# A change to a kernel

A Trainium2 kernel in raw Bass. Each change is traced through the code before it is run; then its result is given, and at the end why.

## The inputs

The reference program's inputs, by name, type and shape:

~~~text
x: float32 [2, 1024, 2048]
ctx_4096: float32 [2, 2048, 2048]
L0_xattn_x1_scale: float32 [1]
L0_xattn_x1_zp: float32 [1]
L0_xattn_x2_scale: float32 [1]
L0_xattn_x2_zp: float32 [1]
L0_ffn_weight_q3: int8 [131072, 12]
L0_ffn_weight_norm: float32 [131072, 1]
L0_ffn_bias: float32 [2048]
~~~

## The kernel

This version passes the check below. Parts that the changes do not touch are left out, as marked.

~~~python
import concourse.bass as bass
from concourse import mybir
from contextlib import ExitStack
P = 128
B, M, D = 2, 1024, 2048
N = 512
NC = D // N
T = D // P
RT = M // P
NT = B * RT
I = 4
G = NT // I
H1 = B * NC * RT // I
GROUP = 32
BYTES = D * 3 // 8
BP = BYTES // P
EPS = 1e-5
RSQRT_SEED = float(0x5F3759DF)
# ... lines 19 to 27 stand in the diff
    ALU = mybir.AluOpType
    ACT = mybir.ActivationFunctionType
    AX = mybir.AxisListType
    x_rows = x.rearrange("b m n -> (b m) n")
    out_rows = out.rearrange("b m n -> (b m) n")
    x1_rows = nc.dram_tensor("x1_scratch", [NT * P, D], fp32, kind="Internal").ap()
    stack = ExitStack()
    with stack:
        def sb(name, shape, dt):
            return stack.enter_context(nc.sbuf_tensor(name, shape, dt))
        def sem(name):
            return stack.enter_context(nc.semaphore(name))
        W = sb("W", [P, NC, 2, T, N], fp16)
        u2 = W[:, 1]
        def u1T_rows(b, r, half):
            rows_ = W[:, NC - 1 - b].rearrange("p a t n -> p (a t n)")
            if half is None:
# ... lines 45 to 54 stand in the diff
        x_q = quant[:, D:2 * D]
# ... lines 56 to 75 stand in the diff
        ident_f = sb("ident_f", [P, P], fp32)
# ... lines 77 to 83 stand in the diff
        bn_g = sb("bn_g", [P, I, NC * 6], fp32)
        mv_x = sb("mv_x", [P, 2, 2], fp32)
        mv_1 = sb("mv_1", [P, I, 2], fp32)
        small = sb("small", [P, 8, I], fp32)
        rowsum = sb("rowsum", [P, NT], fp32)
        rowadd = sb("rowadd", [P, NT], fp32)
        acc = [stack.enter_context(nc.psum_tensor(f"acc{i}", [P, N], fp32)) for i in range(I)]
        tpA = stack.enter_context(nc.psum_tensor("tpA", [P, 2 * N], fp16))
        tpB = stack.enter_context(nc.psum_tensor("tpB", [P, 2 * N], fp16))
# ... lines 93 to 106 stand in the diff
        ident_clear = sem("ident_clear")
        gmax_ready = sem("gmax_ready")
        drv_link = sem("drv_link")
        drv_ready = sem("drv_ready")
        amax_ready = sem("amax_ready")
        wscale_link = sem("wscale_link")
        ctx_rounded = sem("ctx_rounded")
        u2_ready = sem("u2_ready")
# ... lines 115 to 126 stand in the diff
        tile_done = sem("tile_done")
        stats_done = sem("stats_done")
        rowadd_link = sem("rowadd_link")
        ystat_link = sem("ystat_link")
        yh_ready = sem("yh_ready")
        y_ready = sem("y_ready")
        yl_ready = sem("yl_ready")
        yT_done = sem("yT_done")
        yT_ready = sem("yT_ready")
# ... lines 136 to 141 left out
        word_link = sem("word_link")
# ... lines 143 to 145 left out
        wl_ready = sem("wl_ready")
        block = stack.enter_context(nc.Block())
        def tiles_before(h, i):
            return I * h + i + 1
        @block.sync
# ... lines 151 to 167 stand in the diff
                    n, c = RT * (s // NC) + I * j + i, s % NC
                    src = x_rows[n * P:(n + 1) * P, c * N:(c + 1) * N]
                else:
                    g, c = (h - H1) // NC, (h - H1) % NC
                    src = x1_rows[(I * g + i) * P:(I * g + i + 1) * P, c * N:(c + 1) * N]
                if h > 0:
                    sp.wait_ge(stored[i], 16 * h)
                    if h <= H1:
                        sp.wait_ge(stats_done, tiles_before(h - 1, i))
                sp.dma_start(resid[:, i], src).then_inc(resid_loaded[i], 16)
            def load_ahead(h, i):
                if i == 0:
                    load_resid(h, 3)
                elif h + 1 < H1 + G * NC:
                    load_resid(h + 1, i - 1)
            def store_x1(h, i):
                s, j = h // 2, h % 2
# ... lines 185 to 197 stand in the diff
                else:
                    sp.wait_ge(code_link, 16 * c)
                sp.dma_start(bytes_in, wq_chunks[:, bass.ds(c * NC, NC), :]).then_inc(bytes_loaded, 16)
# ... lines 201 to 248 stand in the diff
                    sp.wait_ge(tile_done, h * I + (i + 1))
                    sp.dma_start(out_rows[bass.ds((g * I + i) * P, P), bass.ds(c * N, N)], resid[:, i]).then_inc(stored[i], 16)
# ... lines 251 to 254 left out
                    else:
                        n, cc, j, hh = g * I + (i - 1), c + 1, i - 1, h + 1
# ... lines 257 to 264 stand in the diff
            step2(0, NC - 1, True, False)
            with sp.Fori(1, G - 1) as g:
                with sp.Fori(0, NC - 1) as c:
# ... lines 268 to 275 left out
        def _(pool):
            pool.memset(ones_h[:, :], 1.0).then_inc(const_set, 1)
# ... lines 278 to 282 left out
                                   pattern=[[-1, P]], channel_multiplier=1).then_inc(const_set, 1)
            pool.wait_ge(amax_ready, 1)
# ... lines 285 to 310 stand in the diff
                    act.wait_ge(u1T_done, m * 2 + (a + 1))
# ... lines 312 to 320 stand in the diff
                act.wait_ge(wscale_link, 5)
                act.activation(scaled, psC[:, :], ACT.Copy, scale=wscale).then_inc(scaled_ready, 1)
                for w, (bank, half) in enumerate(((tpB, 0), (tpW, 1))):
                    act.activation(words[:, w].bitcast(fp32), bank[:, half * N:(half + 1) * N], ACT.Copy,
                                   scale=65536.0).then_inc(top_ready, 1)
            def weights_high(n, c, t, src):
                act.wait_ge(wf_ready, n + 1)
# ... lines 328 to 388 stand in the diff
                transposed_y(i, i, 0)
                transposed_y(i, i, 1)
            act.wait_ge(acc_ready, I * H1)
            def next_group(g):
                y_high(g + 1, 0)
                for i in range(I):
                    act.wait_ge(acc_ready, g * (I * NC) + (I * (H1 + NC - 1) + i + 1))
# ... lines 396 to 408 left out
        def _(dve):
            TS, TT, STT = nc.vector.tensor_scalar, nc.vector.tensor_tensor, nc.vector.scalar_tensor_tensor
            def rsqrt(n, signal, base):
                v, y, t = small[:, 0, 0:n], small[:, 1, 0:n], small[:, 2, 0:n]
                TS(y.bitcast(i32), v.bitcast(i32), -0.5, RSQRT_SEED, ALU.mult, ALU.add).then_inc(signal, 1)
                for k in range(NEWTON):
# ... lines 415 to 417 left out
                    STT(t, t, -0.5, v, ALU.mult, ALU.mult).then_inc(signal, 1)
                    dve.wait_ge(signal, base + (3 * k + 3))
                    STT(y, t, 1.5, y, ALU.add, ALU.mult).then_inc(signal, 1)
                dve.wait_ge(signal, base + (3 * NEWTON + 1))
            def x_stats(pair):
                base = pair * XL
# ... lines 424 to 432 stand in the diff
                for a in range(2):
                    last = nc.vector.bn_aggr(mv_x[:, a, :], bn_x[:, a].rearrange("p c k -> p (c k)"))
                last.then_inc(xstat_link, 1)
                dve.wait_ge(xstat_link, base + 2)
                TT(small[:, 0, 0:2], mv_x[:, :, 1], small[:, 4, 0:2], ALU.add).then_inc(xstat_link, 1)
                dve.wait_ge(xstat_link, base + 3)
                rsqrt(2, xstat_link, base + 3)
                TS(small[:, 5, 0:2], small[:, 1, 0:2], inv1, None, ALU.mult).then_inc(xstat_link, 1)
                dve.wait_ge(xstat_link, base + (5 + 3 * NEWTON))
                TT(small[:, 3, 0:2], mv_x[:, :, 0], small[:, 5, 0:2], ALU.mult).then_inc(xstat_link, 1)
                dve.wait_ge(xstat_link, base + (6 + 3 * NEWTON))
                TS(small[:, 6, 0:2], small[:, 3, 0:2], -1.0, par[:, 1:2], ALU.mult, ALU.add).then_inc(xstat_link, 1)
            def take_x(pair, slot):
                m = pair * 2 + slot
# ... lines 447 to 453 stand in the diff
                if s >= 2:
                    dve.wait_ge(acc_ready, RT * (s - 1))
# ... lines 456 to 463 stand in the diff
                   ALU.add).then_inc(col_link, 1)
# ... lines 465 to 479 stand in the diff
                nc.vector.bn_stats(bn_1[:, n, c, :], resid[:, i]).then_inc(stats_done, 1)
            def y_stats(g):
                base = g * YL
                if isinstance(g, int) and g == 0:
                    dve.wait_ge(stats_done, RT * NC)
                    dve.wait_ge(x_rounded, NT)
# ... lines 486 to 491 left out
                for i in range(I):
                    last = nc.vector.bn_aggr(mv_1[:, i, :], bn_g[:, i, :])
# ... lines 494 to 498 left out
                TT(small[:, 3, :], mv_1[:, :, 0], small[:, 1, :], ALU.mult).then_inc(ystat_link, 1)
                nc.vector.tensor_copy(small[:, 5, :], small[:, 1, :]).then_inc(ystat_link, 1)
                dve.wait_ge(ystat_link, base + (6 + 3 * NEWTON))
                TS(small[:, 6, :], small[:, 3, :], -1.0, None, ALU.mult).then_inc(ystat_link, 1)
                dve.wait_ge(ystat_link, base + YL)
# ... lines 504 to 514 stand in the diff
                    dve.wait_ge(normsT_done, c)
                nc.vector.tensor_copy(
                    norms_2[:, :, :].rearrange("p o (k two) -> p (o k) two", two=2),
                    norms_in[:, :, :].rearrange("p o k -> p (o k)").unsqueeze(2).to_broadcast(
                        [P, NC * D // GROUP, 2])).then_inc(norms2_ready, 1)
# ... lines 520 to 544 left out
            def weights_unit2(c, u):
# ... lines 546 to 549 left out
                for k in range(2):
                    last = TS(codes2[:, a, k], words[:, word], 3 * (t + k), 7, ALU.logical_shift_right, ALU.bitwise_and)
# ... lines 552 to 566 left out
            for c_, z_ in ((c1, par[:, 1:2]), (c2, par[:, 3:4])):
                link(TS(c_, z_, 0.0, 255.0, ALU.max, ALU.min))
                link(TS(c_, c_, ROUND, None, ALU.add))
                link(TS(c_, c_, ROUND, None, ALU.subtract))
            TT(d2, c2, par[:, 3:4], ALU.subtract)
# ... lines 572 to 640 stand in the diff
                else:
# ... lines 642 to 647 stand in the diff
                    TS(wexp.bitcast(i32), wexp.bitcast(i32), 0x7F800000, None, ALU.bitwise_and).then_inc(wscale_link, 1)
                    dve.wait_ge(wscale_link, 2)
                    nc.vector.reciprocal(wscale, wexp).then_inc(wscale_link, 1)
                    dve.wait_ge(wscale_link, 3)
# ... lines 652 to 658 stand in the diff
            def residual(h, i, n, c):
                dve.wait_ge(resid_loaded[i], h * 16 + 16)
# ... lines 661 to 667 stand in the diff
                h = g * NC + c + H1
# ... lines 669 to 708 left out
        def _(pe):
            def transpose_x(pair, slot):
                m = pair * 2 + slot
                pe.wait_ge(u1_ready, m + 1)
                for a in range(2):
                    if not (isinstance(m, int) and m == 0):
                        pe.wait_ge(u1T_ready, m * 2 + (a - 1))
                    for t in range(T // 2):
                        k = a * T // 2 + t
                        last = nc.tensor.transpose(tp[a][:, t * P:(t + 1) * P],
                                                   rows[:, slot, k * P:(k + 1) * P], ident_h[:, :])
                    last.then_inc(u1T_done, 1)
            def transpose_y(y):
# ... lines 722 to 732 stand in the diff
                pe.wait_ge(norms2_ready, c + 1)
                for o in range(NC):
                    last = nc.tensor.transpose(psC[:, o * P:(o + 1) * P], norms_2[:, o, :], ident_f[:, :])
                last.then_inc(normsT_done, 1)
                pe.wait_ge(bytesh_ready, c + 1)
                for k in range(BP):
                    bank, half = ((tpA, 0), (tpA, 1), (tpB, 0), (tpB, 1), (tpW, 0), (tpW, 1))[k]
                    for o in range(NC):
# ... lines 741 to 765 stand in the diff
                pe.wait_ge(tile_done, h * I + (i + 1 - I))
                for t in range(T):
                    yh, yl = yT[:, i, 0, t, :], yT[:, i, 1, t, :]
                    wh, wl = W[:, c, 0, t, :], W[:, c, 1, t, :]
                    nc.tensor.matmul(acc[i][:, :], yh, wh, start=(t == 0), stop=False)
                    nc.tensor.matmul(acc[i][:, :], yh, wl, start=False, stop=False)
# ... lines 772 to 804 stand in the diff
                    with pe.Fori(0, 2) as j:
                        step(j)
# ... lines 807 to 850 left out
~~~

## The check

Each version is built for the chip and then run in the instruction-level simulator with its race detector on. The run must end, and the outputs must be finite and agree with the reference within bounds. A version can fail by a data race, a semaphore race, a deadlock, NaN or inf, wrong values, a read of memory that it has not written, or a refusal by the build. The simulator fills memory that was never written with NaN and refuses most reads of bytes that still belong to an earlier tile.

## Change 1, to the kernel above

~~~diff
--- before.py
+++ after.py
@@ -19,9 +19,11 @@
 ROUND = 12582912.0
 NEWTON = 3
 XL = 7 + 3 * NEWTON
+COPIES = 32
 YL = 7 + 3 * NEWTON
 UNITS = T // 2
 WPREP = 3
+DVE_SUMS = WPREP + 1
 def build(nc, x, ctx, s1, z1, s2, z2, wq, wn, bias, out):
     fp32, fp16, i32, i16, u8 = (mybir.dt.float32, mybir.dt.float16, mybir.dt.int32,
                                 mybir.dt.int16, mybir.dt.uint8)
@@ -45,10 +47,10 @@
                 return rows_[:, bass.ds(r * D, D)]
             return rows_[:, bass.ds(r * D + half * (D // 2), D // 2)]
         yT = sb("yT", [P, I, 2, T, P], fp16)
-        loads = yT[:, :].rearrange("p i a t m -> p (i a t m)").bitcast(fp32).rearrange(
+        ctx_in = yT[:, :].rearrange("p i a t m -> p (i a t m)").bitcast(fp32).rearrange(
             "p (a n) -> p a n", a=4)
-        ctx_in = loads[:, 0:2]
-        x_in = loads[:, 2:4]
+        x_in = W[:, 0].rearrange("p a t n -> p (a t n)").bitcast(fp32).rearrange("p (a n) -> p a n", a=4)
+        y0_in = W[:, NC - 1].rearrange("p a t n -> p (a t n)").bitcast(fp32).rearrange("p (a n) -> p a n", a=I)
         full = sb("full", [P, D], fp32)
         quant = full[:, :].bitcast(i16)
         ctx_q = quant[:, 0:D]
@@ -56,20 +58,22 @@
         rows = sb("rows", [P, 2, D], fp16)
         resid = sb("resid", [P, I, N], fp32)
         misc = sb("misc", [P, D], fp32)
-        shift = misc[:, 0:N]
+        shift = misc[0:2 * COPIES, 0:N // 2].bitcast(fp16)
         colpart = misc[:, N:2 * N].bitcast(fp16).rearrange("p (j n) -> p j n", j=2)
         coltmp = misc[:, 2 * N:4 * N].bitcast(fp16).rearrange("p (j n) -> p j n", j=4)
-        words = sb("words", [P, 2, N], i32)
-        bytes_in = words[:, :].rearrange("p a n -> p (a n)").bitcast(u8)[:, 0:NC * BYTES].rearrange(
+        scratch = sb("scratch", [P, 5 * N], fp32)
+        words = scratch[:, 0:2 * N].bitcast(i32).rearrange("p (a n) -> p a n", a=2)
+        bytes_in = scratch[:, 0:2 * N].bitcast(u8)[:, 0:NC * BYTES].rearrange(
             "p (o k) -> p o k", o=NC)
-        norms_all = words[:, :].rearrange("p a n -> p (a n)").bitcast(fp32)
-        wtmp = sb("wtmp", [P, 3 * N], fp32)
+        norms_all = scratch[:, 0:2 * N]
+        wtmp = scratch[:, 2 * N:5 * N]
+        y_in = [full[:, :], scratch[:, 0:D]]
         wf = wtmp[:, 0:2 * N].rearrange("p (a n) -> p a n", a=2)
         codes = wf.bitcast(i32)
         wf2 = full[:, :].rearrange("p (b a n) -> p b a n", b=2, a=2)
         codes2 = rows[:, :].rearrange("p a n -> p (a n)").bitcast(i32).rearrange("p (b a n) -> p b a n", b=2, a=2)
         scaled = wtmp[:, 2 * N:3 * N]
-        bytes_h = wtmp[:, :].bitcast(fp16)[:, 0:NC * BYTES].rearrange("p (o k) -> p o k", o=NC)
+        bytes_h = wtmp.bitcast(fp16)[:, 0:NC * BYTES].rearrange("p (o k) -> p o k", o=NC)
         norms_in = norms_all[:, 3 * D // 8:D // 2].rearrange("p (o k) -> p o k", o=NC)
         norms_2 = sb("norms_2", [P, NC, P], fp32)
         ident_h = sb("ident_h", [P, P], fp16)
@@ -77,7 +81,7 @@
         ones_h = sb("ones_h", [P, P], fp16)
         par = sb("par", [P, 4], fp32)
         drv = sb("drv", [P, 16], fp32)
-        inv1, inv2, c1, c2, d1, d2, s12, s12d1, s12d2, kd1, amax, gmax, wexp, wscale = (
+        inv1, inv2, c1, c2, d1, d2, s12, d1c, s12d2, kd1, amax, gmax, wexp, wscale = (
             drv[:, n:n + 1] for n in range(14))
         bn_x = sb("bn_x", [P, 2, NC, 6], fp32)
         bn_1 = sb("bn_1", [P, NT, NC, 6], fp32)
@@ -93,14 +97,17 @@
         tp = [tpA, tpB]
         psC = stack.enter_context(nc.psum_tensor("psC", [P, N], fp32))
         tpW = stack.enter_context(nc.psum_tensor("tpW", [P, 2 * N], fp16))
+        tpy = [tpA[:, :], tpB[:, :], psC[:, :].bitcast(fp16), tpW[:, :]]
+        sums = tpW[:, 0:2 * NT].bitcast(fp32)
         par_loaded = sem("par_loaded")
         bias_loaded = sem("bias_loaded")
         normsall_loaded = sem("normsall_loaded")
-        ctx_loaded = [sem(f"ctx_loaded{j}") for j in range(2)]
-        x_loaded = [sem(f"x_loaded{j}") for j in range(2)]
+        ctx_loaded = [sem(f"ctx_loaded{j}") for j in range(4)]
+        x_loaded = [sem(f"x_loaded{j}") for j in range(4)]
         resid_loaded = [sem(f"resid_loaded{i}") for i in range(I)]
         stored = [sem(f"stored{i}") for i in range(I)]
-        x1_loaded = sem("x1_loaded")
+        y0_loaded = [sem(f"y0_loaded{i}") for i in range(I)]
+        x1_loaded = [sem(f"x1_loaded{j}") for j in range(2)]
         bytes_loaded = sem("bytes_loaded")
         norms_loaded = sem("norms_loaded")
         const_set = sem("const_set")
@@ -115,12 +122,14 @@
         col_link = sem("col_link")
         colpart_ready = sem("colpart_ready")
         colsum_done = sem("colsum_done")
+        shift_high = sem("shift_high")
         shift_ready = sem("shift_ready")
         xstat_link = sem("xstat_link")
         x_rounded = sem("x_rounded")
         u1_ready = sem("u1_ready")
         u1T_done = sem("u1T_done")
         u1T_ready = sem("u1T_ready")
+        rowsum_done = sem("rowsum_done")
         rowsum_ready = sem("rowsum_ready")
         acc_ready = sem("acc_ready")
         resid_ready = sem("resid_ready")
@@ -151,17 +160,6 @@
         def _(sp):
             for n, v in enumerate((s1, z1, s2, z2)):
                 sp.dma_start(par[:, n:n + 1], v.partition_broadcast(P)).then_inc(par_loaded, 16)
-            def load_ctx(v):
-                b, c, q = v // 16, v // 4 % NC, v % 4
-                if v >= 2:
-                    sp.wait_ge(ctx_rounded, v - 1)
-                src = ctx[b, q * 4 * P:(q + 1) * 4 * P, c * N:(c + 1) * N]
-                sp.dma_start(ctx_in[:, v % 2].rearrange("p (t n) -> p t n", t=4),
-                             src.rearrange("(t p) n -> p t n", p=P)).then_inc(ctx_loaded[v % 2], 16)
-            def load_x(m):
-                if m >= 2:
-                    sp.wait_ge(x_rounded, m - 1)
-                sp.dma_start(x_in[:, m % 2], x_rows[m * P:(m + 1) * P, :]).then_inc(x_loaded[m % 2], 16)
             def load_resid(h, i):
                 if h < H1:
                     s, j = h // 2, h % 2
@@ -185,13 +183,19 @@
                 n, c = RT * (s // NC) + I * j + i, s % NC
                 sp.wait_ge(tile_done, tiles_before(h, i))
                 sp.dma_start(x1_rows[n * P:(n + 1) * P, c * N:(c + 1) * N], resid[:, i]).then_inc(stored[i], 16)
-            def load_x1(y):
-                if isinstance(y, int) and y == 0:
-                    sp.wait_ge(u2_ready, 4 * B * NC)
-                    sp.wait_ge(rowsum_ready, NT)
-                else:
-                    sp.wait_ge(yl_ready, y)
-                sp.dma_start(full[:, :], x1_rows[bass.ds(y * P, P), :]).then_inc(x1_loaded, 16)
+            def load_y0(i):
+                if i == 0:
+                    sp.wait_ge(acc_ready, RT * NC)
+                    for n in range(I):
+                        sp.wait_ge(stored[n], 16 * RT)
+                sp.dma_start(y0_in[:, i], x1_rows[i * P:(i + 1) * P, :]).then_inc(y0_loaded[i], 16)
+            def load_x1(g, i):
+                y = g * I + i
+                if isinstance(g, int) and g == 1 and i < 2:
+                    sp.wait_ge(wl_ready, NC * UNITS)
+                else:
+                    sp.wait_ge(yl_ready, y - 1)
+                sp.dma_start(y_in[i % 2], x1_rows[bass.ds(y * P, P), :]).then_inc(x1_loaded[i % 2], 16)
             def load_weights(c):
                 if isinstance(c, int) and c == 0:
                     sp.wait_ge(amax_ready, 1)
@@ -201,48 +205,25 @@
                 sp.dma_start(norms_in[:, :, :], wn_chunks[:, bass.ds(c * NC, NC), :]).then_inc(norms_loaded, 16)
             wq_chunks = wq.rearrange("g b -> (g b)").rearrange("(o p k) -> p o k", p=P, k=BYTES // 4).bitcast(u8)
             wn_chunks = wn.rearrange("g b -> (g b)").rearrange("(o p k) -> p o k", p=P, k=D // GROUP)
-            load_x(0)
-            load_x(1)
-            for v in range(4):
-                load_ctx(v)
-            load_resid(0, 0)
-            load_x(2)
-            load_x(3)
-            load_resid(0, 1)
-            load_resid(0, 2)
-            load_ctx(4)
-            load_x(4)
-            load_x(5)
+            for i in range(3):
+                load_resid(0, i)
             sp.dma_start(norms_all.rearrange("p (o k) -> p o k", k=D // GROUP), wn_chunks).then_inc(normsall_loaded, 16)
             for h in range(H1):
                 if h == 3:
                     load_weights(0)
-                if h >= H1 - 2:
-                    for n in range(I):
-                        sp.wait_ge(stored[n], 16 * RT)
-                    load_x1(2 * (h - H1 + 2))
                 for i in range(I):
                     store_x1(h, i)
                     load_ahead(h, i)
-                    if i == 0 and h < H1 - 2:
-                        load_ctx(2 * h + 5)
-                    if i == 1 and h < 5:
-                        load_x(2 * h + 6)
-                    if i == 2 and h < H1 - 3:
-                        load_ctx(2 * h + 6)
-                    if i == 3 and h < 5:
-                        load_x(2 * h + 7)
-                    if i == 1 and h >= H1 - 2:
-                        load_x1(2 * (h - H1 + 2) + 1)
+                    if i == I - 1 and H1 - 2 - I <= h < H1 - 2:
+                        load_y0(h - (H1 - 2 - I))
             load_weights(1)
-            sp.wait_ge(shift_ready, B * NC)
-            sp.wait_ge(resid_ready, I * H1)
-            sp.wait_ge(colsum_done, B * NC)
+            sp.wait_ge(acc_ready, I * H1)
             sp.dma_start(misc[:, :], bias.partition_broadcast(P)).then_inc(bias_loaded, 16)
             def step2(g, c, last_c, last_g, weights=False):
                 h = g * NC + c + H1
                 if last_c and not last_g:
-                    load_x1(g * I + I)
+                    load_x1(g + 1, 0)
+                    load_x1(g + 1, 1)
                 for i in range(I):
                     if i == I - 1 and weights:
                         load_weights(c + 2)
@@ -257,8 +238,8 @@
                     if not (last_g and last_c and i > 0):
                         sp.wait_ge(stored[j], hh * 16)
                         sp.dma_start(resid[:, j], x1_rows[bass.ds(n * P, P), bass.ds(cc * N, N)]).then_inc(resid_loaded[j], 16)
-                    if last_c and not last_g and i < I - 1:
-                        load_x1(g * I + (I + i + 1))
+                    if last_c and not last_g and i < I - 2:
+                        load_x1(g + 1, i + 2)
             with sp.Fori(0, NC - 2) as c:
                 step2(0, c, False, False, True)
             step2(0, NC - 2, False, False)
@@ -285,26 +266,40 @@
             pool.partition_all_reduce(gmax, amax, P, bass.bass_isa.ReduceOp.max).then_inc(gmax_ready, 1)
         @block.scalar
         def _(act):
-            def round_ctx(vp, slot):
-                v = vp * 2 + slot
-                act.wait_ge(ctx_loaded[slot], vp * 16 + 16)
+            def load_ctx(v):
+                b, c, q = v // 16, v // 4 % NC, v % 4
+                load_ctx_at(v % 4 if v < 4 else v % 2, b * D + q * 4 * P, c * N)
+            def load_ctx_at(slot, row, col):
+                src = ctx_rows[bass.ds(row, 4 * P), bass.ds(col, N)]
+                act.dma_start(ctx_in[:, slot].rearrange("p (t n) -> p t n", t=4),
+                              src.rearrange("(t p) n -> p t n", p=P)).then_inc(ctx_loaded[slot], 16)
+            def x_slot(pair, a):
+                return 2 * (pair % 2) + a if isinstance(pair, int) and pair < 4 else a
+            def load_x(pair, a):
+                slot = x_slot(pair, a)
+                act.dma_start(x_in[:, slot], x_rows[bass.ds((pair * 2 + a) * P, P), :]).then_inc(x_loaded[slot], 16)
+            def round_ctx(vp, a):
+                v = vp * 2 + a
+                if isinstance(vp, int) and vp < 2:
+                    slot = v
+                    act.wait_ge(ctx_loaded[slot], 16)
+                else:
+                    slot = a
+                    act.wait_ge(ctx_loaded[slot], vp * 16)
                 if not (isinstance(v, int) and v == 0):
                     act.wait_ge(u2_ready, v)
                 act.activation(ctx_q, ctx_in[:, slot], ACT.Relu, bias=par[:, 3:4], scale=inv2).then_inc(ctx_rounded, 1)
-            def round_x(pair, slot):
-                m = pair * 2 + slot
-                act.wait_ge(x_loaded[slot], pair * 16 + 16)
+            def round_x(pair, a, load):
+                m, slot = pair * 2 + a, x_slot(pair, a)
+                act.wait_ge(x_loaded[slot], 16 * (pair // 2 + 1) if isinstance(pair, int) and pair < 4 else pair * 16 - 16)
                 act.wait_ge(xstat_link, pair * XL + XL)
                 if not (isinstance(m, int) and m == 0):
                     act.wait_ge(u1_ready, m)
-                    act.wait_ge(rowsum_ready, m)
-                act.activation(x_q, x_in[:, slot], ACT.Relu, bias=small[:, 6, slot:slot + 1],
-                               scale=small[:, 5, slot:slot + 1]).then_inc(x_rounded, 1)
-            def sum_x(pair, slot):
-                m = pair * 2 + slot
-                act.wait_ge(u1_ready, m + 1)
-                act.activation(x_q.bitcast(fp16), rows[:, slot], ACT.Copy,
-                               accum_out=rowsum[:, bass.ds(m, 1)]).then_inc(rowsum_ready, 1)
+                act.activation(x_q, x_in[:, slot], ACT.Relu, bias=small[:, 6, a:a + 1],
+                               scale=small[:, 5, a:a + 1]).then_inc(x_rounded, 1)
+                if load is not None:
+                    act.wait_ge(x_rounded, m + 1)
+                    load_x(load, a)
             def transposed_x(pair, slot, b):
                 m = pair * 2 + slot
                 for a in range(2):
@@ -312,9 +307,7 @@
                     act.activation(u1T_rows(b, m - RT * b, a), tp[a][:, :], ACT.Copy).then_inc(u1T_ready, 1)
             def shift_rows(s):
                 act.wait_ge(colsum_done, s + 1)
-                if s > 0:
-                    act.wait_ge(resid_ready, RT * s)
-                act.activation(shift, psC[:, :], ACT.Copy, scale=s12d1).then_inc(shift_ready, 1)
+                act.activation(shift, psC[0:2 * COPIES, :], ACT.Copy, scale=d1c[0:2 * COPIES]).then_inc(shift_high, 1)
             def weights_prep(c):
                 act.wait_ge(normsT_done, c + 1)
                 act.wait_ge(bytesT_done, c + 1)
@@ -328,61 +321,101 @@
                 act.activation(W[:, c, 0, bass.ds(t, 2), :], src, ACT.Copy).then_inc(wh_ready, 1)
             def y_high(g, i):
                 y = g * I + i
-                act.wait_ge(x1_loaded, y * 16 + 16)
+                if isinstance(g, int) and g == 0:
+                    src = y0_in[:, i]
+                    act.wait_ge(y0_loaded[i], 16)
+                else:
+                    src = y_in[i % 2]
+                    act.wait_ge(x1_loaded[i % 2], g * 32 + (16 * (i // 2) - 16))
                 act.wait_ge(ystat_link, g * YL + YL)
                 if not (isinstance(y, int) and y == 0):
                     act.wait_ge(yT_done, y * 4 - 2)
                 else:
                     act.wait_ge(u1T_done, 2 * NT)
-                act.activation(rows[:, 0], full[:, :], ACT.Identity, bias=small[:, 6, i:i + 1],
+                act.activation(rows[:, 0], src, ACT.Identity, bias=small[:, 6, i:i + 1],
                                scale=small[:, 5, i:i + 1]).then_inc(yh_ready, 1)
             def transposed_y(y, i, part):
                 for a in range(2):
                     act.wait_ge(yT_done, y * 4 + (2 * part + a + 1))
                     act.activation(yT[:, i, part, a * T // 2:(a + 1) * T // 2, :].rearrange("p t m -> p (t m)"),
-                                   tp[a][:, :], ACT.Copy).then_inc(yT_ready, 1)
+                                   tpy[2 * part + a], ACT.Copy).then_inc(yT_ready, 1)
+            ctx_rows = ctx.rearrange("b k n -> (b k) n")
+            for pair, v in ((0, 0), (1, 2)):
+                for a in range(2):
+                    load_x(pair, a)
+                for a in range(2):
+                    load_ctx(v + a)
+            def ctx_unit(v):
+                round_ctx(v // 2, v % 2)
+                nxt = v + 4 if v < 2 else v + 2
+                if v not in (2, 3):
+                    act.wait_ge(ctx_rounded, v + 1)
+                    load_ctx(nxt)
             act.wait_ge(drv_ready, 1)
-            def round_pair(pair):
-                round_x(pair, 0)
-                sum_x(pair, 0)
-                round_x(pair, 1)
-                sum_x(pair, 1)
-            round_pair(0)
-            round_ctx(0, 0)
+            ctx_unit(0)
+            round_x(0, 0, 2)
+            round_x(0, 1, 2)
+            ctx_unit(1)
             transposed_x(0, 0, 0)
             transposed_x(0, 1, 0)
-            round_ctx(0, 1)
-            round_ctx(1, 0)
-            round_ctx(1, 1)
+            ctx_unit(2)
+            round_x(1, 0, 3)
+            round_x(1, 1, 3)
+            ctx_unit(3)
             shift_rows(0)
-            round_pair(1)
             transposed_x(1, 0, 0)
             transposed_x(1, 1, 0)
-            for j in range(2):
-                round_ctx(j + 2, 0)
-                round_pair(j + 2)
-                transposed_x(j + 2, 0, 0)
-                transposed_x(j + 2, 1, 0)
-                round_ctx(j + 2, 1)
+            round_x(2, 0, 4)
+            round_x(2, 1, 4)
+            transposed_x(2, 0, 0)
+            transposed_x(2, 1, 0)
+            round_x(3, 0, None)
+            round_x(3, 1, None)
+            ctx_unit(4)
+            transposed_x(3, 0, 0)
+            transposed_x(3, 1, 0)
+            ctx_unit(5)
+            ctx_unit(6)
+            ctx_unit(7)
             for s in range(1, B * NC - 1):
                 if s == WPREP:
                     weights_prep(0)
                 shift_rows(s)
-                with act.Fori(0, 2) as j:
-                    round_ctx(j + (2 * s + 2), 0)
+                def step(j):
+                    h = j + 2 * s
+                    def ctx_step(a):
+                        round_ctx(h + 2, a)
+                        if isinstance(j, int):
+                            if h + 3 >= 2 * B * NC:
+                                return
+                            now = nxt = (h + 3) // 2
+                        else:
+                            now, nxt = s + 1, s + 2
+                        act.wait_ge(ctx_rounded, h * 2 + (a + 5))
+                        row = [b * D + q * 4 * P for b, q in ((now // NC, 2 + a), (nxt // NC, a))]
+                        col = [n % NC * N for n in (now, nxt)]
+                        load_ctx_at(a, j * (row[1] - row[0]) + row[0] if now != nxt else row[(h + 3) % 2 == 0],
+                                    j * (col[1] - col[0]) + col[0])
+                    ctx_step(0)
                     if s in (1, 2):
-                        round_x(j + (2 * s + 2), 0)
-                        sum_x(j + (2 * s + 2), 0)
-                    round_ctx(j + (2 * s + 2), 1)
+                        more = s == 1 or (isinstance(j, int) and j == 0)
+                        round_x(h + 2, 0, h + 3 if more else None)
+                    ctx_step(1)
                     if s in (1, 2):
-                        round_x(j + (2 * s + 2), 1)
-                        transposed_x(j + (2 * s + 2), 0, 1)
-                        sum_x(j + (2 * s + 2), 1)
-                        transposed_x(j + (2 * s + 2), 1, 1)
+                        round_x(h + 2, 1, h + 3 if more else None)
+                        transposed_x(h + 2, 0, 1)
+                        transposed_x(h + 2, 1, 1)
                     if s >= WPREP:
                         n = j + 2 * (s - WPREP)
                         weights_high(n, 0, n * 2, wf)
+                if s in (2, B * NC - 2):
+                    for j in range(2):
+                        step(j)
+                else:
+                    with act.Fori(0, 2) as j:
+                        step(j)
             shift_rows(B * NC - 1)
+            act.wait_ge(shift_ready, B * NC)
             act.wait_ge(ctx_rounded, 4 * B * NC)
             for i in range(I):
                 y_high(0, i)
@@ -424,9 +457,14 @@
                 if not (isinstance(pair, int) and pair == 0):
                     dve.wait_ge(x_rounded, pair * 2)
                 for a in range(2):
-                    dve.wait_ge(x_loaded[a], pair * 16 + 16)
+                    if isinstance(pair, int) and pair < 4:
+                        slot = 2 * (pair % 2) + a
+                        dve.wait_ge(x_loaded[slot], 16 * (pair // 2 + 1))
+                    else:
+                        slot = a
+                        dve.wait_ge(x_loaded[slot], pair * 16 - 16)
                     for c in range(NC):
-                        last = nc.vector.bn_stats(bn_x[:, a, c, :], x_in[:, a, c * N:(c + 1) * N])
+                        last = nc.vector.bn_stats(bn_x[:, a, c, :], x_in[:, slot, c * N:(c + 1) * N])
                 last.then_inc(xstat_link, 1)
                 dve.wait_ge(xstat_link, base + 1)
                 nc.vector.memset(small[:, 4, :], EPS)
@@ -447,7 +485,6 @@
                 dve.wait_ge(x_rounded, m + 1)
                 if not (isinstance(m, int) and m < 2):
                     dve.wait_ge(u1T_done, m * 2 - 2)
-                    dve.wait_ge(rowsum_ready, m - 1)
                 TS(rows[:, slot], x_q, 255.0, c1, ALU.min, ALU.subtract).then_inc(u1_ready, 1)
             def take_ctx(vp, slot, s, q):
                 dve.wait_ge(ctx_rounded, vp * 2 + (slot + 1))
@@ -456,8 +493,8 @@
                 TS(u2[:, s % 2, bass.ds(q * 4, 4), :], ctx_q.rearrange("p (t n) -> p t n", t=4),
                    255.0, c2, ALU.min, ALU.subtract).then_inc(u2_ready, 1)
             def sum_ctx(s, j):
-                n = j + 2 * s
-                dve.wait_ge(u2_ready, n * 2 + 2)
+                n = j + 2 * (s - DVE_SUMS)
+                dve.wait_ge(u2_ready, s * 4 + (j * 2 + 2))
                 if not (isinstance(n, int) and n == 0):
                     dve.wait_ge(colpart_ready, n)
                 TT(coltmp, u2[:, s % 2, bass.ds(j * 8, 4), :], u2[:, s % 2, bass.ds(j * 8 + 4, 4), :],
@@ -465,15 +502,18 @@
                 dve.wait_ge(col_link, n * 2 + 1)
                 TT(coltmp[:, 0:2], coltmp[:, 0:2], coltmp[:, 2:4], ALU.add).then_inc(col_link, 1)
                 dve.wait_ge(col_link, n * 2 + 2)
-                if s > 0:
+                if s > DVE_SUMS:
                     dve.wait_ge(colsum_done, s)
                 TT(colpart[:, j, :], coltmp[:, 0], coltmp[:, 1], ALU.add).then_inc(colpart_ready, 1)
-            def add_shift(h, i, s):
+            def shift_low(s):
+                low = slice(COPIES, 2 * COPIES)
+                dve.wait_ge(shift_high, s + 1)
+                STT(shift[low], psC[low, :], d1c[low], shift[low], ALU.mult, ALU.subtract).then_inc(shift_ready, 1)
+            def row_sums(b):
+                dve.wait_ge(rowsum_done, RT * (b + 1))
+                nc.vector.tensor_copy(rowsum[:, RT * b:RT * (b + 1)], sums[:, RT * b:RT * (b + 1)]).then_inc(rowsum_ready, 1)
+            def finish_x1(h, i, n, c):
                 dve.wait_ge(resid_loaded[i], h * 16 + 16)
-                dve.wait_ge(shift_ready, s + 1)
-                TT(resid[:, i], resid[:, i], shift, ALU.add).then_inc(resid_ready, 1)
-            def finish_x1(h, i, n, c):
-                dve.wait_ge(resid_ready, h * I + (i + 1))
                 dve.wait_ge(acc_ready, h * I + (i + 1))
                 STT(resid[:, i], acc[i][:, :], s12, resid[:, i], ALU.mult, ALU.add).then_inc(tile_done, 1)
                 dve.wait_ge(tile_done, h * I + (i + 1))
@@ -504,11 +544,12 @@
             def take_y(g, i):
                 y = g * I + i
                 dve.wait_ge(yh_ready, y + 1)
-                TS(full[:, :], full[:, :], small[:, 5, i:i + 1], small[:, 6, i:i + 1], ALU.mult, ALU.add).then_inc(y_ready, 1)
+                src = y0_in[:, i] if isinstance(g, int) and g == 0 else y_in[i % 2]
+                TS(src, src, small[:, 5, i:i + 1], small[:, 6, i:i + 1], ALU.mult, ALU.add).then_inc(y_ready, 1)
                 dve.wait_ge(y_ready, y + 1)
                 if not (isinstance(y, int) and y == 0):
                     dve.wait_ge(yT_done, y * 4)
-                TT(rows[:, 1], full[:, :], rows[:, 0], ALU.subtract).then_inc(yl_ready, 1)
+                TT(rows[:, 1], src, rows[:, 0], ALU.subtract).then_inc(yl_ready, 1)
             def weights_in(c):
                 dve.wait_ge(norms_loaded, c * 16 + 16)
                 if not (isinstance(c, int) and c == 0):
@@ -572,69 +613,77 @@
             link(TT(d1, c1, par[:, 1:2], ALU.subtract))
             TS(kd1, d1, float(D), None, ALU.mult)
             TT(s12d2, s12, d2, ALU.mult)
-            TT(s12d1, s12, d1, ALU.mult).then_inc(drv_ready, 1)
+            TS(d1c, d1, 1.0 / COPIES, None, ALU.mult).then_inc(drv_ready, 1)
             dve.wait_ge(drv_ready, 1)
             x_stats(0)
+            take_ctx(0, 0, 0, 0)
             take_x(0, 0)
             take_x(0, 1)
-            take_ctx(0, 0, 0, 0)
             take_ctx(0, 1, 0, 1)
-            sum_ctx(0, 0)
+            x_stats(1)
             take_ctx(1, 0, 0, 2)
-            take_ctx(1, 1, 0, 3)
-            sum_ctx(0, 1)
-            x_stats(1)
             take_x(1, 0)
             take_x(1, 1)
-            dve.wait_ge(normsall_loaded, 16)
-            nc.vector.tensor_reduce(out=amax, in_=norms_all, axis=AX.X, op=ALU.max,
-                                    apply_absolute_value=True).then_inc(amax_ready, 1)
+            take_ctx(1, 1, 0, 3)
             for s in range(B * NC):
                 b, c = s // NC, s % NC
+                shift_low(s)
                 if s == WPREP:
                     weights_words(0)
                 if s == B * NC - 1:
                     y_stats(0)
+                if s == NC + 1:
+                    row_sums(1)
                 def step(j):
                     h = j + 2 * s
                     def tile(i):
                         finish_x1(h, i, j * I + (RT * b + i), c)
                     n = j + 2 * (s - WPREP)
-                    if s == B * NC - 1:
-                        take_y(0, 2 * j)
-                    if s == 0:
-                        add_shift(h, 0, s)
+                    if s == 0 and j == 0:
+                        x_stats(2)
+                        tile(0)
+                        take_x(2, 0)
+                        take_x(2, 1)
+                        tile(1)
+                        x_stats(3)
+                        tile(2)
+                        take_x(3, 0)
+                        tile(3)
+                        take_x(3, 1)
+                        take_ctx(2, 0, 1, 0)
+                    elif s == 0:
+                        tile(0)
+                        take_ctx(2, 1, 1, 1)
+                        tile(1)
+                        take_ctx(3, 0, 1, 2)
+                        tile(2)
+                        take_ctx(3, 1, 1, 3)
+                        tile(3)
+                    elif s in (1, 2):
+                        x_stats(h + 2)
                         tile(0)
                         take_ctx(h + 2, 0, s + 1, j * 2)
-                        x_stats(h + 2)
                         take_x(h + 2, 0)
+                        tile(1)
+                        take_ctx(h + 2, 1, s + 1, j * 2 + 1)
                         take_x(h + 2, 1)
-                    else:
-                        if s < 3:
-                            x_stats(h + 2)
-                        if s < B * NC - 1:
-                            take_ctx(h + 2, 0, s + 1, j * 2)
-                        add_shift(h, 0, s)
-                        if s < 3:
-                            take_x(h + 2, 0)
+                        tile(2)
+                        tile(3)
+                    elif s < B * NC - 1:
                         tile(0)
-                    add_shift(h, 1, s)
-                    tile(1)
-                    if s == B * NC - 1:
-                        take_y(0, 2 * j + 1)
-                    else:
+                        take_ctx(h + 2, 0, s + 1, j * 2)
+                        tile(1)
                         take_ctx(h + 2, 1, s + 1, j * 2 + 1)
                         sum_ctx(s + 1, j)
-                    add_shift(h, 2, s)
-                    if s in (1, 2):
-                        take_x(h + 2, 1)
-                    tile(2)
-                    add_shift(h, 3, s)
-                    if WPREP <= s < B * NC - 1:
+                        tile(2)
                         weights_unit(n, 0, (s - WPREP) // 2)
-                    tile(3)
-                    if WPREP <= s < B * NC - 1:
+                        tile(3)
                         weights_low(n, 0, n * 2, wf)
+                    else:
+                        for i in range(I):
+                            if i % 2 == 0:
+                                take_y(0, 2 * j + i // 2)
+                            tile(i)
                 if s in (0, B * NC - 1):
                     for j in range(2):
                         step(j)
@@ -642,6 +691,11 @@
                     with dve.Fori(0, 2) as j:
                         step(j)
                 if s == 0:
+                    row_sums(0)
+                    dve.wait_ge(normsall_loaded, 16)
+                    nc.vector.tensor_reduce(out=amax, in_=norms_all, axis=AX.X, op=ALU.max,
+                                            apply_absolute_value=True).then_inc(amax_ready, 1)
+                if s == 1:
                     dve.wait_ge(gmax_ready, 1)
                     TS(wexp, gmax, 2.0 ** -100, 2.0 ** 100, ALU.max, ALU.min).then_inc(wscale_link, 1)
                     dve.wait_ge(wscale_link, 1)
@@ -652,7 +706,7 @@
                     TS(wscale, wscale, 2.0 / 7.0, None, ALU.mult).then_inc(wscale_link, 2)
                 if s == WPREP - 1:
                     weights_in(0)
-            dve.wait_ge(rowsum_ready, NT)
+            dve.wait_ge(rowsum_ready, B)
             TS(rowadd[:, :], rowsum[:, :], kd1, s12d2, ALU.add, ALU.mult).then_inc(rowadd_link, 1)
             dve.wait_ge(rowadd_link, 1)
             dve.wait_ge(bias_loaded, 16)
@@ -661,7 +715,7 @@
                 STT(resid[:, i], resid[:, i], rowadd[:, bass.ds(n, 1)], misc[:, bass.ds(c * N, N)],
                     ALU.add, ALU.add).then_inc(resid_ready, 1)
             def finish_out(h, i):
-                dve.wait_ge(resid_ready, h * I + (i + 1))
+                dve.wait_ge(resid_ready, (h - H1) * I + (i + 1))
                 dve.wait_ge(acc_ready, h * I + (i + 1))
                 STT(resid[:, i], acc[i][:, :], wexp, resid[:, i], ALU.mult, ALU.add).then_inc(tile_done, 1)
             def step2(g, c):
@@ -722,11 +776,11 @@
                 for part, ready in enumerate((yh_ready, yl_ready)):
                     pe.wait_ge(ready, y + 1)
                     for a in range(2):
-                        if not (isinstance(y, int) and y == 0 and part == 0):
-                            pe.wait_ge(yT_ready, y * 4 + (2 * part + a - 1))
+                        if not (isinstance(y, int) and y == 0):
+                            pe.wait_ge(yT_ready, y * 4 + (2 * part + a - 3))
                         for t in range(T // 2):
                             k = a * T // 2 + t
-                            last = nc.tensor.transpose(tp[a][:, t * P:(t + 1) * P],
+                            last = nc.tensor.transpose(tpy[2 * part + a][:, t * P:(t + 1) * P],
                                                        rows[:, part, k:D:T], ident_h[:, :])
                         last.then_inc(yT_done, 1)
             def transpose_weights(c):
@@ -741,25 +795,42 @@
                         last = nc.tensor.transpose(bank[:, half * N + o * P:half * N + (o + 1) * P],
                                                    bytes_h[:, o, k:BYTES:BP], ident_h[:, :])
                 last.then_inc(bytesT_done, 1)
-            def sum_columns(s):
-                pe.wait_ge(colpart_ready, 2 * (s + 1))
+            def sum_slices(s, q0, q1):
                 if s > 0:
                     pe.wait_ge(shift_ready, s)
                 if s == WPREP:
                     pe.wait_ge(scaled_ready, 1)
+                for t in range(4 * q0, 4 * q1):
+                    last = nc.tensor.matmul(psC[:, :], ones_h[:, :], u2[:, s % 2, t, :], start=(t == 0), stop=(t == T - 1))
+                if q1 == 4:
+                    last.then_inc(colsum_done, 1)
+            def sum_columns(s):
+                pe.wait_ge(colpart_ready, 2 * (s - DVE_SUMS + 1))
+                pe.wait_ge(shift_ready, s)
                 for j in range(2):
                     last = nc.tensor.matmul(psC[:, :], ones_h[:, :], colpart[:, j, :], start=(j == 0), stop=(j == 1))
                 last.then_inc(colsum_done, 1)
+            def slices1(i, s, r, ts):
+                for t in ts:
+                    nc.tensor.matmul(acc[i][:, :], u1T_rows(s // NC, r, None)[:, t * P:(t + 1) * P],
+                                     u2[:, s % 2, t, :], start=(t == 0), stop=False)
+            def finish1(i, s, r):
+                pe.wait_ge(shift_ready, s + 1)
+                nc.tensor.matmul(acc[i][:, :], ones_h[0:2 * COPIES, :], shift, start=False, stop=True).then_inc(acc_ready, 1)
+                if s % NC == 0:
+                    b = s // NC
+                    for t in range(T):
+                        last = nc.tensor.matmul(sums[:, bass.ds(RT * b + r, 1)], u1T_rows(b, r, None)[:, t * P:(t + 1) * P],
+                                                ones_h[:, 0:1], start=(t == 0), stop=(t == T - 1))
+                    last.then_inc(rowsum_done, 1)
             def product1(h, i, s, j):
                 b = s // NC
                 if s % NC == 0:
                     pe.wait_ge(u1T_ready, (j * I + (RT * b + i + 1)) * 2)
                 if not (isinstance(h, int) and h == 0):
                     pe.wait_ge(tile_done, h * I + (i + 1 - I))
-                for t in range(T):
-                    last = nc.tensor.matmul(acc[i][:, :], u1T_rows(b, j * I + i, None)[:, t * P:(t + 1) * P],
-                                            u2[:, s % 2, t, :], start=(t == 0), stop=(t == T - 1))
-                last.then_inc(acc_ready, 1)
+                slices1(i, s, j * I + i, range(T))
+                finish1(i, s, j * I + i)
             def product2(h, i, y, c, first):
                 if first:
                     pe.wait_ge(yT_ready, y * 4 + 4)
@@ -772,33 +843,51 @@
                     last = nc.tensor.matmul(acc[i][:, :], yl, wh, start=False, stop=(t == T - 1))
                 last.then_inc(acc_ready, 1)
             pe.wait_ge(const_set, 3)
-            for slot in range(2):
-                transpose_x(0, slot)
-            for s in range(B * NC):
+            for a in range(2):
+                transpose_x(0, a)
+            for q in range(4):
+                pe.wait_ge(u2_ready, q + 1)
+                sum_slices(0, q, q + 1)
+                for i in range(2):
+                    if q == 0:
+                        pe.wait_ge(u1T_ready, 2 * i + 2)
+                    slices1(i, 0, i, range(4 * q, 4 * q + 4))
+            for a in range(2):
+                transpose_x(1, a)
+            for i in range(2):
+                finish1(i, 0, i)
+            for i in range(2):
+                product1(0, 2 + i, 0, 0)
+                transpose_x(2, i)
+            for i in range(I):
+                product1(1, i, 0, 1)
+                if i < 2:
+                    transpose_x(3, i)
+            for s in range(1, B * NC):
                 if s == WPREP:
                     pe.wait_ge(shift_ready, s)
                     pe.wait_ge(u1T_ready, 2 * NT)
+                    pe.wait_ge(rowsum_ready, 1)
                     transpose_weights(0)
                 pe.wait_ge(u2_ready, 4 * (s + 1))
-                sum_columns(s)
+                if s < DVE_SUMS:
+                    sum_slices(s, 0, 4)
+                else:
+                    sum_columns(s)
+                if s == NC:
+                    pe.wait_ge(word_link, 4)
                 def step(j):
                     h = j + 2 * s
                     for i in range(I):
                         product1(h, i, s, j)
-                        if s == 0 and j == 0 and i < 2:
-                            transpose_x(1, i)
-                        if s == 0 and j == 0 and i == 3:
-                            transpose_x(2, 0)
-                            transpose_x(2, 1)
-                        if s == 0 and j == 1 and i < 2:
-                            transpose_x(3, i)
                         if s in (1, 2) and i in (1, 3):
                             transpose_x(h + 2, i // 2)
-                        if i in (1, 3) and s == B * NC - 1:
-                            if i == 1:
-                                pe.wait_ge(word_link, 4)
+                        if s == B * NC - 1 and i in (1, 3):
+                            if i == 1 and j == 0:
+                                pe.wait_ge(rowsum_ready, B)
+                                pe.wait_ge(shift_ready, B * NC)
                             transpose_y(j * 2 + i // 2)
-                if s in (0, B * NC - 1):
+                if s == B * NC - 1:
                     for j in range(2):
                         step(j)
                 else:
~~~

### Trace

1. Hunks in diff order.
 - Constants: `COPIES=32`, `DVE_SUMS=4`.
 - Buffers: `x_in` becomes four slots in `W[:, 0]`, `y0_in` four in `W[:, 3]`, `ctx_in` four over `yT`. `shift` becomes fp16 on 64 partitions. `words` and `wtmp` merge into `scratch`, and `y_in` is `full` or `scratch[:, 0:D]`.
 - PSUM: `tpy` adds psC and tpW for y transposes, and `sums` sits in tpW.
 - Semaphores: wider `ctx_loaded` and `x_loaded`; new `y0_loaded`, `shift_high`, `rowsum_done`; `x1_loaded` split in two.
 - SP: loses the ctx/x loads and gains `load_y0`.
 - Act: issues ctx/x loads; `sum_x` goes.
 - DVE: `add_shift` goes; `shift_low` and `row_sums` arrive.
 - PE: `sum_slices`, `finish1`, new start order.

2. Space. `scratch` is 5N fp32, exactly the old 2N words plus 3N wtmp. `W[:, 0]` holds 2·16·512 fp16 = 8192 fp32 = 4 × 2048, so four slots fit. PSUM stays at four acc plus tpA, tpB, psC, tpW = eight banks. Eight fp16 transposes of 128 columns fill one 2 KiB bank.

3. ctx loads. v=0..3 use slots 0..3; later v use v%2. Units 0 and 1 load v=4, 5 after `ctx_rounded` 1, 2; units 4..7 load 6..9. v=4 waits `vp * 16` = 32 on slot 0, which is v0 plus v4. In the loop at s=1, j=0, v=8 is rounded, the wait is `h * 2 + (a + 5)` = 9, and v=10 loads with column block 2, q=2; j=1 gives block 3, q=0. At s=2 (unrolled), h=5 gives now=4, so b=1, block 0, q=a, which is v=16. At s=6, h=12 loads v=30, and h=13 returns since 16 >= 16. Indices and counts agree.

4. x loads. Pairs 0..3 alternate slots {0,1},{2,3}; from pair 4 the slot is a. Slot 0 receives pairs 0, 2, 4, 5, 6, 7: 16, 32, 48, 64, 80, 96, and pair 4 waits 4·16−16 = 48. Each overwrite follows `xstat_link` (DVE statistics read) and `x_rounded, m + 1` (Act read). `W[:, 0]` becomes weights only from s=3, behind `wf_ready`, which follows `take_x` of every x tile on DVE.

5. Does the start deadlock? DVE: stats 0, ctx 0, x 0, x 1, ctx 1, stats 1, ctx 2, x 2, x 3, ctx 3, then `shift_low(0)`. Act: ctx 0, x 0, x 1, ctx 1, transposed 0 and 1, ctx 2, x 2, x 3, ctx 3, `shift_rows(0)`. PE transposes m=0, 1, then sums per q. `colsum_done` 1 needs only `u2_ready` 4. PE's m=3 transpose waits `u1T_ready` 5, which Act gives after `shift_rows(0)`, already fed. `take_x(2, 1)` waits `u1T_done` 8, met before `finish1`. `take_x(3, 0)` waits `u1T_done` 10 and `x_rounded` 7; Act gets there after PE transposes m=5, itself after `product1(0, 3, ...)`, which needs no DVE tile. PE's m=7 waits `u1T_ready` 13, after Act's ctx 4, whose wait is `u2_ready` 4. No cycle.

6. Loop s=1, 2. PE at i=1 waits for `u1_ready` from `take_x(h + 2, 0)`, which DVE issues after `tile(0)` only. `take_x(h + 2, 1)` needs the previous pair transposed, done in the previous h. `shift_rows(1)` needs `u2_ready` 8, and DVE has issued v=7 at the end of s=0. It flows.

7. Shift arithmetic. High is colsum·d1/32 in fp16; `shift_low` computes psC·d1c − high on partitions 32..63, one quadrant, one PSUM input. `ones_h[0:64]` sums 32 highs and 32 lows to d1·colsum, and s12 scales it at the end. Magnitude at |d1|≤0.5 is about 522240·0.5/32 = 8160, inside fp16. Low and high are both written before `shift_ready`.

8. Shift and psC reuse. `shift_rows(s)` waits `colsum_done` s+1; its matmul follows all `finish1` of s−1, and by the Trainium skill's TensorE page matmuls complete in program order. PE overwrites psC only after `shift_ready` s, behind both readers. Act and DVE read psC in turn through `shift_high`.

9. `sums` in tpW. Each column's group opens with start and closes before the next. The skill's PSUM page says first_mm clears bits, not data, so earlier columns survive. Batch 0 is copied after `rowsum_done` 8, and `transpose_weights(0)` waits `rowsum_ready` 1. Batch 1 begins at s=4 behind `word_link` 4. The definition of `weights_words` is left out; the old code placed the same wait before reusing these transpose banks. DVE copies at s=5 after 16, and `transpose_y(0)` waits `rowsum_ready` 2.

10. Column sums. DVE sums start for s+1=4 at s=3, so n=0 matches `s - DVE_SUMS`; PE waits `colpart_ready` 2 at s=4. Reuse at s=5 waits `colsum_done` 5. For s<4 PE reads u2 directly, and the u2 slot is rewritten only after `acc_ready` RT(s−1).

11. y0 loads. H1=16, so h=10..13. `acc_ready` 32 ends every b=0 product, and its row sums ended at s=0, so `W[:, 3]` is free. `stored` 128 means eight stores per buffer, covering h=0, 2, 4, 6. At s=7, `take_y(0, 0)` needs Act's y_high, whose waits are met. `take_y(0, 1)` needs PE's transposes after i=1, independent of `tile(2)`. No cycle.

12. x1 loads. y=4 waits `wl_ready` 32, all weights, so `full` and `scratch` are free. y=6 waits `yl_ready` 5, the same value the old i=0 load met. Counts: g=1, i=0 waits 16; i=2 waits 32; g=2, i=0 waits 48. psC and tpW for y=4 follow that load, hence also the last weights.

13. tpy reuse. `y * 4 + (2 * part + a - 3)` is the previous y's read of that same bank. The first psC use is behind `shift_ready` 8, and `yT` writes are behind `ctx_rounded` 32.

14. Removed counts. `resid_ready` now starts at step 2, and `finish_out` uses `(h - H1)`. The bias load waits `acc_ready` 64, which covers the shift and colpart reads. d1c is written last, with `drv_ready`.

15. Forecast: a pass. The riskiest new access is `sums` sharing tpW with the byte transposes, closed by `pe.wait_ge(rowsum_ready, 1)` and `pe.wait_ge(word_link, 4)`. Residual doubt lies in the left-out weights lines.

Verdict before the run: it passes the check (chance of passing: 83 in 100).

### Result

The version failed with a data race.

~~~text
RaceCondition: Single-core race (core 0)
WRITE(rows) without proper synchronization with prior op READ(rows) which is DVE instruction #664, but this WRITE is only synchronized with DVE instructions through #662.
Prior Instruction I-3786 : DVE TensorTensor wait:S[yT_done]>=16 out=[dt.float16@rows_set+2048:[[4096, 128], [1, 2048]]] in=[dt.float32@full_set:[[2048, 128], [1, 2048]], dt.float16@rows_set:[[4096, 128], [1, 2048]]] op=AluOpType.subtract  update:S[yl_ready]++1
Current Instruction I-1562 : ACT Activation wait:S[yT_done]>=18 out=[dt.float16@rows_set:[[4096, 128], [1, 2048]]] in=[dt.float32@scratch_set:[[2560, 128], [1, 2048]], dt.float32@small_set+25:[[32, 128], [1, 1]], dt.float32@small_set+21:[[32, 128], [1, 1]], 0] func=ActivationFunctionType.Identity  update:S[yh_ready]++1
~~~

## Trying a fix

The wait of 16 marks DVE's subtraction for y=4, which reads `rows[:, 0]` and raises `yl_ready` to 5. The write is Act's `y_high` for y=5: its source is scratch and its wait is 5·4−2 = 18. Those 18 transposes cover only the high half of y=4, so PE has finished with `rows[:, 0]` but DVE may not have. Formerly `load_x1(y)` waited `yl_ready` y, so `x1_loaded` carried that order. The change prefetches y=5 behind `wl_ready`, and later tiles behind `yl_ready, y - 1`, one too few. `y_high` must itself wait for `yl_ready` y. Tightening the loads would undo the double buffer. In group 0, `transposed_y(i, i, 1)` of the previous tile already supplies the order.

~~~diff
--- before.py
+++ after.py
@@ -331,4 +331,5 @@
                 if not (isinstance(y, int) and y == 0):
                     act.wait_ge(yT_done, y * 4 - 2)
+                    act.wait_ge(yl_ready, y)
                 else:
                     act.wait_ge(u1T_done, 2 * NT)
~~~

Count y of `yl_ready` comes from the subtraction of tile y−1, the last DVE read of that tile's high part in `rows[:, 0]`. The next increment needs `yh_ready` y+1, so it follows the wait. The old loads imposed the same order before `y_high`, so no new cycle is expected. One patched line serves every later group too. What remains is a second fault hidden behind this one, in the left-out group loop or the psC and tpW reuse. Chance of passing: 85 in 100.

The patched version passed the check.

The run confirms that one wait closes the race; the patched version was not run on a chip. The 18 above is a count of `yT_done` increments, not of transposes: each increment follows eight transposes, and only the last two of the 18 belong to the high half of y=4. It is a cure: count y is exactly the subtraction that must finish. For y=1 to 4 the wait adds nothing new. It gives up the overlap of `y_high` with the previous tile's subtraction, which the kernel before the change lacked too, and keeps the early loads. Waiting `yl_ready` y in `load_x1` would also order the pair, but that was not run, and whether SP could then stall at the early load of y=5 rests on left-out lines.

## Why change 1 failed

A single buffer may be rewritten only after each engine that reads it has finished. The Trainium skill's architecture page supplies the rule: engines run in parallel and synchronize only through semaphores. Before the change the wait in `load_x1`, made for `full`, protected `rows[:, 0]` as well. A chip would be exposed too: Act may overwrite the high part while DVE still subtracts it, giving a wrong low part.

The trace in hindsight. Step 12 is where it went wrong. It says "y=6 waits `yl_ready` 5, the same value the old i=0 load met". The comparison is true: the load that the old code issued at i=0 was y=5, and it waited 5. It shows only that the wait can be met. Tile for tile, y=6 used to wait 6.

Besides the counts and the reuse of psC and tpW, the step asked only whether the source buffers `full` and `scratch` were free. It assumed that this wait protected nothing else. No step listed the readers of a tile's high part in `rows[:, 0]`, which are PE's transposes and DVE's subtraction, against the waits left in `y_high`. Step 15's forecast of a pass was false for the same reason, and the access it called the riskiest was not the one that failed.

Step 5 has a smaller slip: `colsum_done` 1 does not need only `u2_ready` 4, because PE also passes the waits for `u1T_ready` 2 and 4 at q=0. Act meets these before ctx 2, so the step's conclusion stands.

For y=1 to 4, the `transposed_y(i, i, 1)` calls of group 0 precede `y_high` on Act, and their wait for PE's low-part transposes supplies an order. That makes y=5 the first tile to try by hand.

To carry over. When a load's wait is loosened, as here by the move to a double buffer, list every other buffer whose reuse was ordered through that load, here the single `rows[:, 0]`, and check that each reader on each engine is still ordered before the next write, by a direct wait or through a chain of other waits.
